# A change to a kernel

A Trainium2 kernel in raw Bass. Each change is traced through the code before it is run; then its result is given, and at the end why.

## The inputs

The reference program's inputs, by name, type and shape:

~~~text
x: float32 [8, 128, 256]
ctx_2048: float32 [8, 128, 256]
mask_Bx1x2048_fk1: float32 [8, 1, 256]
mask_BxS2_bk0: bool [8, 128]
L0_xattn_Wq: float32 [128, 128]
L0_xattn_bq: float32 [128]
L0_xattn_Wk: float32 [128, 128]
L0_xattn_bk: float32 [128]
L0_xattn_Wv: float32 [128, 128]
L0_xattn_bv: float32 [128]
L0_ffn_gate_w: float32 [256, 8]
L0_ffn_gate_b: float32 [8]
L0_ffn_w1: float32 [8, 256, 1024]
L0_ffn_b1: float32 [8, 1024]
L0_ffn_w2: float32 [8, 1024, 256]
L0_ffn_b2: float32 [8, 256]
L1_xattn_context_lens: int32 [1]
L1_xattn_Wq: float32 [256, 256]
L1_xattn_bq: float32 [256]
L1_xattn_gq: float32 [256]
L1_xattn_Wk: float32 [256, 256]
L1_xattn_bk: float32 [256]
L1_xattn_gk: float32 [256]
L1_xattn_Wv: float32 [256, 256]
L1_xattn_bv: float32 [256]
L1_xattn_Wk_img: float32 [256, 256]
L1_xattn_bk_img: float32 [256]
L1_xattn_gk_img: float32 [256]
L1_xattn_Wv_img: float32 [256, 256]
L1_xattn_bv_img: float32 [256]
L1_xattn_Wo: float32 [256, 256]
L1_xattn_bo: float32 [256]
L1_ffn_W1: float32 [1024, 256]
L1_ffn_b1: float32 [1024]
L1_ffn_W2: float32 [256, 1024]
L1_ffn_b2: float32 [256]
L1_ffn_s_act1: float32 [1]
L1_ffn_s_act2: float32 [1]
L2_xattn_Wq: float32 [256, 2048]
L2_xattn_Wk: float32 [256, 2048]
L2_xattn_Wv: float32 [256, 2048]
L2_xattn_Wo: float32 [2048, 256]
L2_ffn_W: float32 [256, 256]
L2_ffn_b: float32 [256]
L2_ffn_lora_A: float32 [8, 16, 256]
L2_ffn_lora_B: float32 [8, 256, 16]
L2_ffn_gate_w: float32 [8, 256]
L2_ffn_gate_b: float32 [8]
L3_ffn_attn_norm_w: float32 [256]
L3_ffn_q_w: float32 [2048, 256]
L3_ffn_k_w: float32 [512, 256]
L3_ffn_v_w: float32 [512, 256]
L3_ffn_o_w: float32 [256, 2048]
L3_ffn_q_norm_w: float32 [128]
L3_ffn_k_norm_w: float32 [128]
L3_ffn_ffn_norm_w: float32 [256]
L3_ffn_gate_w: float32 [8, 256]
L3_ffn_wg: float32 [8, 176, 256]
L3_ffn_wu: float32 [8, 176, 256]
L3_ffn_wd: float32 [8, 256, 176]
~~~

## The kernel

This version passes the check below. Parts that the changes do not touch are left out, as marked.

~~~python
from contextlib import ExitStack
import numpy as np
import concourse.bass as bass
from concourse import mybir
# ... lines 5 to 10 stand in the diff
B, T, D = 8, 128, 256
NT = B * T
KD = D // 128
NE = 8
H = 16
NEG = 1.0e6
F0 = 1024
FC = F0 // 128
# ... lines 19 to 23 left out
LN_FIRST = B
class Arena:
    def __init__(self, base):
        self.base, self.at = base, 0
    def view(self, shape, dtype=F32):
# ... lines 29 to 34 left out
            flat = flat.bitcast(dtype)
        if len(shape) == 2:
            return flat
        names = "abcdef"[:len(shape) - 1]
        return flat.rearrange(f"p ({' '.join(names)}) -> p {' '.join(names)}",
                              **dict(zip(names, shape[1:])))
# ... lines 41 to 47 stand in the diff
    ex = ExitStack()
    with ex:
        def sb(name, shape, dt=F32):
            return ex.enter_context(nc.sbuf_tensor(name, shape, dt))
        def sem(name):
            return ex.enter_context(nc.semaphore(name))
        P = ex.enter_context(nc.psum_tensor("P", [128, 8, 512], F32))
        X = sb("X", [128, B, D])
        XN = sb("XN", [128, B, D])
        XNT = sb("XNT", [128, KD, NT + T])
        CX = sb("CX", [128, B, D])
        CT = sb("CT", [128, KD, NT + T])
        idf = sb("idf", [128, 128])
        idb = sb("idb", [128, 128], BF16)
        ones = sb("ones", [128, 128])
# ... lines 63 to 67 left out
        big1 = sb("big1", [128, 16384])
        big2 = sb("big2", [128, 10240])
        big3 = sb("big3", [128, 10800])
        small = sb("small", [128, 4400])
        sm = Arena(small)
        ld_x, ld_c, ld_id = sem("ld_x"), sem("ld_c"), sem("ld_id")
        cst_p, cst_v = sem("cst_p"), sem("cst_v")
        ln_st, ln_mv, ln_ve, ln_rs, xn_ready = map(
            sem, ("ln_st", "ln_mv", "ln_ve", "ln_rs", "xn_ready"))
        tb_pe, tb_ev = sem("tb_pe"), sem("tb_ev")
        g_step, g_exp = sem("g_step"), sem("g_exp")
        def wait_alone(eng, signal, value):
            if not isinstance(value, int):
                eng.compute_val(value)
                eng.wait_ge(ld_id, 16)
            eng.wait_ge(signal, value)
        def ln_stats(dve, call, u, b, final=None):
            if final:
                wait_alone(dve, *final)
            dve.bn_stats(lstat[:, u, :], X[:, b, :]).then_inc(ln_st, 1)
            wait_alone(dve, ln_st, call + 1)
            dve.bn_aggr(lmv[:, u, :], lstat[:, u, :]).then_inc(ln_mv, 1)
            dve.wait_ge(ln_mv, call + 1)
            dve.tensor_scalar(lve[:, u, :], lmv[:, u, 1:2], EPS_LN, None, ALU.add).then_inc(ln_ve, 1)
        def ln_apply(dve, call, u, b):
            dve.wait_ge(ln_rs, call + 1)
            dve.tensor_scalar(XN[:, b, :], X[:, b, :], lmv[:, u, 0:1], lrs[:, u, :],
                              ALU.subtract, ALU.mult).then_inc(xn_ready, 1)
        def ln_rsqrt(pool, call, u):
            pool.wait_ge(ln_ve, call + 1)
            pool.tensor_tensor(lrs[:, u, :], lve[:, u, :], mhalf[:, 0:1], ALU.pow).then_inc(ln_rs, 1)
        def transposes_pe(pe, s, src):
            for b in range(B):
                pe.wait_ge(xn_ready, B * s + b + 1)
# ... lines 102 to 150 left out
        a_stk = [[sem(f"a_stk{p}{half}") for half in range(2)] for p in range(2)]
        a_ld0, a_ldv, a_qb, a_ve, a_ab, a_free = map(sem, ("a_ld0", "a_ldv", "a_qb", "a_ve", "a_ab", "a_free"))
        def s0_loads(sp):
# ... lines 154 to 157 left out
            sp.dma_start(X[:, 0:2, :], x_cbt[:, 0:2, :]).then_inc(a_ld0, 16)
            for dst, src in ((wqT, a_wqT), (wkT, a_wkT), (bqk[:, 0:1], a_bq), (bqk[:, 1:2], a_bk),
                             (CX[:, 0:2, :], ctx_cbt[:, 0:2, :]), (TMf[:, 0:2 * D], rows(mask_row[:, 0:2 * D]))):
                sp.dma_start(dst, src).then_inc(a_ld, 16)
            sp.dma_start(idf[:, :], ident).then_inc(ld_id, 16)
            sp.wait_ge(a_one, 1)
            sp.dma_start(SCR1, onerow).then_inc(a_exd, 16)
            sp.wait_ge(a_exs, 12)
            sp.dma_start(SCRE[:, 0], exq).then_inc(a_exd, 16)
            sp.dma_start(SCRE[:, 1], exk).then_inc(a_exd, 16)
            sp.dma_start(X[:, 2:8, :], x_cbt[:, 2:8, :]).then_inc(ld_x, 16)
            sp.dma_start(CX[:, 2:8, :], ctx_cbt[:, 2:8, :]).then_inc(ld_c, 16)
            for dst, src in ((wvT, a_wvT), (bvb, rows(a_bv)), (tmT, maskT), (selm, a_sel),
                             (TMf[:, 2 * D:], rows(mask_row[:, 2 * D:]))):
                sp.dma_start(dst, src).then_inc(a_ldv, 16)
            sp.dma_start(CT[:, :, 0:NT], ctxT.rearrange("(k p) n -> p k n", p=128)).then_inc(ld_c, 16)
            sp.wait_ge(a_exd, 48)
        def s0_stack(sp, n, half):
# ... lines 176 to 180 left out
            for i in range(3):
                q = SCR[n, i, 0].rearrange("(d h) t -> d (h t)", h=H)[:, cols]
                k = SCR[n, :, 1].rearrange("j (d h) t -> d j (h t)", h=H)[:, :, cols]
                sp.dma_start(QS[p][24 * i:24 * i + 24, h0:h0 + 8, :].rearrange("p h t -> p (h t)"),
                             q.rearrange("d (a n) -> d a n", a=1).broadcast_to([8, 3, 8 * D])).then_inc(done, 16)
                sp.dma_start(KS[p][24 * i:24 * i + 24, h0:h0 + 8, :].rearrange("p h t -> p (h t)"), k).then_inc(done, 16)
            for e, S in enumerate((QS, KS)):
                sp.dma_start(S[p][72:90, h0:h0 + 8, :], SCRE[n, e].rearrange("r (a t) -> r a t", a=1)
                             .broadcast_to([18, 8, D])).then_inc(done, 16)
        def s0_sp(sp):
            def split_out(n):
                sp.wait_ge(a_parts, n + 1)
                sp.dma_start(SCR[n].rearrange("i a c t -> c (i a) t"),
                             parts.rearrange("p i a t -> p (i a) t")).then_inc(a_scr, 16)
                sp.wait_ge(a_scr, 16 * (n + 1))
            def max_rows(n):
                sp.wait_ge(a_mtc, n + 1)
                for i in range(3):
                    sp.dma_start(QS[n % 2][90 + i:91 + i, :, :].rearrange("p h t -> p (h t)"),
                                 mTs[32 * i:32 * i + 32, :]).then_inc(a_mrow, 16)
# ... lines 201 to 203 left out
            for p in range(2):
                sp.dma_start(KS[p][90:93, :, :].rearrange("p h t -> p (h t)"), SCR1).then_inc(a_exd, 16)
            sp.wait_ge(a_exd, 80)
# ... lines 207 to 211 left out
            max_rows(0)
            for n in range(1, B):
                if n + 1 < B:
                    s0_stack(sp, n + 1, 0)
                if n + 2 < B:
                    split_out(n + 2)
# ... lines 218 to 225 stand in the diff
                if n == 0:
                    pe.wait_ge(a_ld, 96)
                else:
                    pe.wait_ge(a_qb, n)
                if n == 2:
                    pe.wait_ge(ld_c, 32)
# ... lines 232 to 242 left out
            def scores(n, h):
                if h % 8 == 0:
                    pe.wait_ge(a_stk[n % 2][h // 8], 128 * (n // 2) + 128)
# ... lines 246 to 251 left out
            def turned(n, h):
                if h == 0:
                    pe.wait_ge(a_mrow, 48 * n + 48)
                if n == 0 and h == 0:
                    pe.wait_ge(a_exd, 80)
                if n > 0 or h > 1:
                    pe.wait_ge(a_e, H * n + h - 1)
                for c in range(2):
                    t = pe.matmul(P[:, 2 + h % 2, c * D:c * D + D], KS[n % 2][0:93, h, c * 128:c * 128 + 128],
                                  QS[n % 2][0:93, h, :], start=True, stop=True)
                t.then_inc(a_p2, 1)
            def weigh(n, q):
                if q == 0:
                    pe.wait_ge(a_vp, n + 1)
# ... lines 266 to 276 left out
            def place(n):
                pe.wait_ge(a_ab, n + 1)
                if n > 0:
                    pe.wait_ge(a_o, n)
# ... lines 281 to 284 left out
                t.then_inc(a_ot, 1)
# ... lines 286 to 363 left out
        def s0_dve(dve):
            def finish(m, h):
                call = LN_FIRST + m
# ... lines 367 to 443 left out
        def s0_pool(pool):
            def split(n):
                pool.wait_ge(a_qb, n + 1)
                if n == 0:
                    pool.wait_ge(a_ld, 96)
                else:
                    pool.wait_ge(a_scr, 16 * n)
                if n == 2:
                    pool.wait_ge(a_ldv, 80)
                pool.tensor_tensor(qkf, qkb, TM[:, n:n + 1, :].broadcast_to([128, 2, D]), ALU.mult).then_inc(a_qkf, 1)
                pool.wait_ge(a_qkf, n + 1)
                pool.tensor_copy(parts[:, 0], qkf).then_inc(a_p, 1)
                pool.wait_ge(a_p, 3 * n + 1)
                pool.tensor_tensor(qkr, qkf, parts[:, 0], ALU.subtract).then_inc(a_p, 1)
                pool.wait_ge(a_p, 3 * n + 2)
                pool.tensor_copy(parts[:, 1], qkr).then_inc(a_p, 1)
                pool.wait_ge(a_p, 3 * n + 3)
                pool.tensor_tensor(parts[:, 2], qkr, parts[:, 1], ALU.subtract).then_inc(a_parts, 1)
            def scale(m):
                pool.wait_ge(a_rz, m + 1)
                pool.tensor_tensor(Rz, Rz, TM[:, m, :], ALU.mult).then_inc(a_rt, 1)
            def values(n):
# ... lines 466 to 468 left out
                if n == 0:
                    pool.wait_ge(a_zero, 2)
                    pool.wait_ge(a_ldv, 80)
                pool.tensor_tensor(Vt, Vt, bvb.rearrange("p (a d) -> p a d", a=1).broadcast_to([128, 2, 128]),
                                   ALU.add).then_inc(a_cc, 1)
                pool.wait_ge(a_cc, n + 1)
# ... lines 475 to 480 left out
                t.then_inc(a_vp, 1)
# ... lines 482 to 486 left out
            split(1)
            for n in range(B + 2):
                if n >= 2:
                    scale(n - 2)
                    ln_rsqrt(pool, LN_FIRST + n - 2, 0)
                if n < B:
# ... lines 493 to 502 stand in the diff
        LG = sm.view([128, B, NE])
        comb = sm.view([128, B, NE])
        ccomb = sm.view([128, 2, B])
        ge = sm.view([128, B, NE])
        gt = [sm.view([128, B * NE, NE]) for _ in range(2)]
        low = sm.view([128, NE * NE])
# ... lines 509 to 518 stand in the diff
                ins.then_inc(g_step, 1)
                dve.wait_ge(g_step, k[0])
            def over_e(v):
                return v.rearrange("p (b a) -> p b a", a=1).broadcast_to([128, B, NE])
            step(dve.tensor_reduce(gm[:, 0], LG, AX.X, ALU.max))
            step(dve.tensor_tensor(ge, LG, over_e(gm[:, 0]), ALU.subtract))
# ... lines 525 to 528 left out
            for b in range(B):
                o = other[:, b:b + 1, :].broadcast_to([128, NE, NE])
                for g, op in ((0, ALU.is_gt), (1, ALU.is_equal)):
                    t = dve.tensor_tensor(gt[g][:, b * NE:b * NE + NE, :], o, mine[:, b * NE:b * NE + NE, :], op)
            step(t)
            step(dve.tensor_tensor(gt[1].rearrange("p (b e) f -> p b (e f)", b=B),
                                   gt[1].rearrange("p (b e) f -> p b (e f)", b=B),
# ... lines 536 to 544 stand in the diff
            step(dve.tensor_tensor(gm[:, 1], gm[:, 1], gm[:, 2], ALU.add))
            step(dve.reciprocal(gm[:, 3], gm[:, 1]))
            step(dve.tensor_tensor(comb, comb, over_e(gm[:, 3]), ALU.mult))
        def gates_act(act, c):
            act.wait_ge(g_step, 14 * c + 2)
            act.activation(ge, ge, ACT.Exp).then_inc(g_exp, 1)
        def logits_pe(pe, c, weights, loaded, pe_done, act_done, turned):
            pe.wait_ge(loaded[0], loaded[1])
            for t in range(2):
                pe.wait_ge(tb_ev, B * (c - 1) + 4 * t + 4)
                for k in range(KD):
                    m = pe.matmul(P[0:NE, 2 + t, :], weights[:, k, :], XNT[:, k, 512 * t:512 * t + 512],
                                  start=(k == 0), stop=(k == KD - 1))
                m.then_inc(pe_done, 1)
            for b in range(B):
                pe.wait_ge(act_done, b // 4 + 1)
                m = pe.transpose(P[:, 4, b * NE:b * NE + NE], lgT[:, b * T:b * T + T], idf[0:NE, 0:NE])
            m.then_inc(turned, 1)
        def logits_act(act, pe_done, act_done):
            for t in range(2):
                act.wait_ge(pe_done, t + 1)
                act.activation(lgT[:, 512 * t:512 * t + 512], P[0:NE, 2 + t, :], ACT.Copy).then_inc(act_done, 1)
        def s1_sp0(sp):
# ... lines 568 to 687 stand in the diff
        def pairs(eng, steps):
            with eng.Fori(0, B // 2) as i:
                for step in steps:
                    for u in range(2):
                        step(u, 2 * i + u)
        def mine(n, k=1, j=None):
            return k * (n + 2) + (k if j is None else j)
        def before(n, k=1, j=None):
# ... lines 696 to 721 left out
        c_m = [sm.view([128, H]) for _ in range(2)]
        c_rzt = [sm.view([128, H]) for _ in range(2)]
        c_sst, c_vet, c_rst = (sm.view([128, 2, 2]) for _ in range(3))
        (c_ld, c_cur, c_pj, c_qkf, c_v, c_ss, c_ve, c_rs, c_qkn, c_tr, c_qkT, c_kbd, c_s, c_mx, c_sub, c_exp,
         c_t, c_PT, c_pv, c_rz, c_o, c_ot, c_oT, c_y, c_yb, c_x) = (
            sem("c_" + n) for n in ("ld cur pj qkf v ss ve rs qkn tr qkT kbd s mx sub exp t PT pv rz o ot oT y yb x"
# ... lines 728 to 733 stand in the diff
                sp.dma_start(dst, src).then_inc(c_ld, 16)
            for dst, src in ((d_w1f, d_w1.rearrange("(k p) f -> p k f", p=128)),
                             (d_w2f, d_w2.rearrange("(f p) d -> p f d", p=128))):
                sp.dma_start(dst, src).then_inc(d_ld, 16)
        def heads8(u, c):
            return P[:, 4 * u + 2:4 * u + 4, :].rearrange("p a (h t) -> p (a h) t", t=T)
        def s2_pe(pe):
# ... lines 741 to 744 left out
            def project(u, n):
                pe.wait_ge(c_cur, mine(n))
# ... lines 747 to 754 left out
            def turn(u, n):
                pe.wait_ge(c_qkn, mine(n))
                for j in range(4):
                    m = pe.transpose(P[:, 4 * u, j * T:j * T + T],
                                     c_qn[u][:, j // 2, j % 2 * 128:j % 2 * 128 + 128], idf[:, :])
                m.then_inc(c_tr, 1)
            def scores(c):
                def step(u, n):
                    pe.wait_ge(c_kbd, mine(n, 2, c + 1))
                    if c == 0:
                        pe.wait_ge(c_PT, before2(n, u))
                    else:
                        pe.wait_ge(c_sub, mine2(n, u, 1))
                    for a in range(2):
                        m = pe.matmul(P[:, 4 * u + 2 + a, :], c_qT[u][:, c, :],
                                      c_kb[u][:, c, 4 * a:4 * a + 4, :], start=True, stop=True)
                    m.then_inc(c_s, 1)
                return step
            def turn_probs(c):
                def step(u, n):
                    pe.wait_ge(c_exp, mine2(n, u, c + 1))
                    if c == 0:
                        pe.wait_ge(c_sub, mine2(n, u, 2))
                    else:
                        pe.wait_ge(c_PT, mine2(n, u, 1))
                    for h in range(8):
                        m = pe.transpose(heads8(u, c)[:, h, :], c_sc[u][:, 8 * c + h, :], idf[:, :])
                    m.then_inc(c_t, 1)
# ... lines 783 to 803 left out
        def s2_dve(dve):
# ... lines 805 to 810 left out
            def bias(u, n):
# ... lines 812 to 835 left out
                def step(u, n):
                    dve.wait_ge(c_s, mine2(n, u, c + 1))
                    mx = c_m[u][:, 8 * c:8 * c + 8]
                    dve.tensor_reduce(mx, heads8(u, c), AX.X, ALU.max).then_inc(c_mx, 1)
                    dve.wait_ge(c_mx, mine2(n, u, c + 1))
                    dve.wait_ge(c_t, before2(n, u))
                    dve.tensor_tensor(c_sc[u][:, 8 * c:8 * c + 8, :], heads8(u, c),
                                      mx.rearrange("p (h a) -> p h a", a=1).broadcast_to([128, 8, T]),
                                      ALU.subtract).then_inc(c_sub, 1)
# ... lines 845 to 883 left out
                def step(u, n):
                    act.wait_ge(c_sub, mine2(n, u, c + 1))
                    h = c_sc[u][:, 8 * c:8 * c + 8, :]
                    act.activation(h, h, ACT.Exp, scale=0.25).then_inc(c_exp, 1)
                return step
            def copy_probs(c):
                def step(u, n):
                    act.wait_ge(c_t, mine2(n, u, c + 1))
                    act.wait_ge(c_pv, before(n))
                    act.activation(c_pt[u][:, 8 * c:8 * c + 8, :], heads8(u, c), ACT.Copy).then_inc(c_PT, 1)
# ... lines 894 to 899 left out
            def step(u, n):
                wait_alone(pool, sem_used, before(n))
                pool.tensor_copy(xt[u], XNT[:, :, bass.ds(n * T, T)])
                pool.tensor_copy(ct[u], CT[:, :, bass.ds(n * T, T)]).then_inc(sem_cur, 1)
# ... lines 904 to 937 left out
        def s3_dve(dve):
            k = [0]
            def step(ins):
                k[0] += 1
                ins.then_inc(d_st, 1)
                dve.wait_ge(d_st, k[0])
# ... lines 944 to 967 left out
            def bias(b, inv, scale, a, r, m, s):
# ... lines 969 to 1205 left out
        def s5_pe(pe):
# ... lines 1207 to 1217 left out
            def turn(u, n):
                pe.wait_ge(f_c, mine(n))
                pe.wait_ge(f_T, before(n))
                pe.transpose(P[:, u, 0:128], f_xc[u], idf[:, :]).then_inc(f_t, 1)
# ... lines 1222 to 1289 left out
        def s6_pe(pe):
# ... lines 1291 to 1300 left out
            def turn(u, n):
                pe.wait_ge(m_pn, mine(n))
                pe.wait_ge(m_T, before(n))
                pe.transpose(P[:, 2 + u, 0:T], m_t[u], idf[:, :]).then_inc(m_tr, 1)
# ... lines 1305 to 1322 left out
        def s6_dve(dve):
# ... lines 1324 to 1331 left out
            def mask_mul(u, n):
                dve.wait_ge(m_sc, mine(n))
                dve.wait_ge(m_exp, before(n))
                dve.scalar_tensor_tensor(out=m_s[u], in0=P[:, 4 + u, 0:T], scalar=1.0 / 16.0,
                                         in1=m_mul[:, bass.ds(n * T, T)], op0=ALU.mult, op1=ALU.mult).then_inc(m_a, 1)
            def mask_add(u, n):
                dve.wait_ge(m_a, mine(n))
                dve.tensor_tensor(m_s[u], m_s[u], m_add[:, bass.ds(n * T, T)], ALU.add).then_inc(m_b, 1)
            def maximum(u, n):
                dve.wait_ge(m_b, mine(n))
                dve.tensor_reduce(m_mx[u], m_s[u], AX.X, ALU.max, negate=True).then_inc(m_max, 1)
# ... lines 1343 to 1345 left out
            def valid(u, n):
                dve.wait_ge(m_rz, mine(n))
                dve.tensor_tensor(m_r[u], m_r[u], m_val[:, bass.ds(n, 1)], ALU.mult).then_inc(m_rv, 1)
# ... lines 1349 to 1351 left out
            def add(u, n):
                dve.wait_ge(m_y, mine(n))
                dve.tensor_tensor(slot_of(X, n), slot_of(X, n), P[:, 6 + u, 0:D], ALU.add).then_inc(m_x, 1)
# ... lines 1355 to 1358 left out
        def s6_pool(pool):
            pool.sem_inc(m_cur, 2)
            pool.wait_ge(tb_ev, 6 * B)
            def get(u, n):
                wait_alone(pool, m_sc, before(n))
                pool.tensor_copy(m_xt[u], XNT[:, :, bass.ds(n * T, T)]).then_inc(m_cur, 1)
# ... lines 1365 to 1384 left out
        h_pq, h_pkv, h_qt, h_kt, h_s, h_t, h_pv, h_y, i_lg, i_lt, i_up, i_dn = pe_again = (
            a_qk, a_p1, a_p2, a_pv, a_v, a_mt, a_ot, c_pj, c_tr, c_s, c_t, c_pv)
        (h_tab, h_h2, h_r1, h_qrd, h_k1, h_k2, h_krd, h_vs, h_max, h_bias, h_rz, h_pn, h_oT, h_hid, h_x,
         i_LG, i_a, i_acc) = dve_again = (
            a_zero, a_one, a_max, a_m, a_x, a_mp, a_mtc, a_exs, a_free, a_rz, a_o, a_tmq, c_qkf, c_v, c_qkn,
            c_kbd, c_mx, c_sub)
# ... lines 1391 to 1397 stand in the diff
                eng.sem_clear(s)
        def s7_sp(sp):
            for dst, src in ((h_an, rows(h_norm)), (h_fn, rows(i_norm)), (h_qw, rows(h_qn)), (h_kw, rows(h_kn)),
                             (h_c, h_cos), (h_sn, h_sin), (h_ca, causal)):
                sp.dma_start(dst, src).then_inc(h_lt, 16)
            sp.wait_ge(xn_ready, 6 * B)
            for dst, src in ((h_wks, h_wk), (h_wvs, h_wv), (h_wqs, h_wq)):
                sp.dma_start(dst, src.rearrange("(k p) n -> p k n", p=128)).then_inc(h_ld, 16)
            sp.dma_start(h_wos, h_wo.rearrange("(h p) d -> p h d", p=128)).then_inc(h_ld, 16)
        def s7_pe(pe):
            for signal in (h_pq, h_pkv, h_qt, h_kt, h_s, h_t, h_pv, h_y):
                pe.sem_inc(signal, 1)
# ... lines 1410 to 1428 left out
            def turn(bank, src, done):
                for j in range(4):
                    t = pe.transpose(P[:, bank, j * T:j * T + T], src[:, j, :], idf[:, :])
                t.then_inc(done, 1)
# ... lines 1433 to 1550 left out
        def s7_dve(dve):
# ... lines 1552 to 1565 left out
            def rotate(bank, C, S, done):
                src = P[:, bank, :].rearrange("p (j d) -> p j d", j=4)
# ... lines 1568 to 1690 left out
        def s8_pe(pe):
            transposes_pe(pe, 8, XN)
            logits_pe(pe, 8, i_gs, (i_ld, 16), i_lg, i_lgT, i_lt)
            def up(r, q, u):
                for c in range(2):
                    if not (isinstance(r, int) and r == 0):
                        pe.wait_ge(i_a, 2 * r + c - 1)
                    for bank, w in ((c, i_wgs), (2 + c, i_wus)):
                        for k in range(KD):
                            m = pe.matmul(P[:, bank, :], w[u][:, k, 128 * c:128 * c + 128],
                                          XNT[:, k, 512 * (q % 2):512 * (q % 2) + 512], start=(k == 0),
                                          stop=(k == KD - 1))
                    m.then_inc(i_up, 1)
            def down(r, q):
                for t in range(4):
                    pe.wait_ge(i_acc, B + 4 * r + t - 1)
                    for c in range(2):
                        if t == 0:
                            pe.wait_ge(i_a, 2 * r + c + 1)
                        m = pe.matmul(P[:, 6 + t % 2, 0:D], i_as[q % 2][c][:, t * T:t * T + T], i_wds[q // 2][:, c, :],
                                      start=(c == 0), stop=(c == 1))
                    m.then_inc(i_dn, 1)
# ... lines 1713 to 1715 left out
            def body(i, last):
                for q in range(4):
                    r = 4 * i + q
                    if not (last and q == 3):
                        if q == 1:
                            pe.wait_ge(i_w[1], 64 * i + 64)
                        if q == 3:
                            pe.wait_ge(i_w[0], 64 * i + 128)
                        up(r + 1, (q + 1) % 4, (q + 1) % 4 // 2)
                    down(r, q)
            experts(pe, body)
        def s8_act(act):
# ... lines 1728 to 1730 left out
            def body(i, last):
                for q in range(4):
                    r = 4 * i + q
                    for c in range(2):
                        act.wait_ge(i_up, 2 * r + c + 1)
                        act.activation(i_si[c], P[:, c, :], ACT.Silu).then_inc(i_sl, 1)
            experts(act, body)
        def s8_dve(dve):
# ... lines 1739 to 1748 left out
            def body(i, last):
# ... lines 1750 to 1769 left out
        def s8_pool(pool):
            pool.wait_ge(g_step, 42)
            def body(i, last):
                for u in range(2):
                    wait_alone(pool, i_acc, 16 * i + 8 * u + 1)
                    pool.tensor_copy(ccomb[:, u, :], comb[:, :, bass.ds(2 * i + u, 1)].rearrange("p b a -> p (b a)")
                                     if not isinstance(i, int) else comb[:, :, 2 * i + u]).then_inc(i_cc, 1)
# ... lines 1777 to 1779 left out
        def _(sp):
# ... lines 1781 to 1791 left out
            for half in range(2):
                sp.wait_ge(i_acc, B + 60 + 4 * half)
                sp.dma_start(out[4 * half:4 * half + 4].rearrange("b c t -> c b t"),
                             X[:, 4 * half:4 * half + 4, :]).then_inc(ld_x, 16)
            sp.wait_ge(ld_x, 48)
        @block.gpsimd
        def _(pool):
            pool.memset(mhalf[:, :], -0.5).then_inc(cst_p, 1)
            pool.memset(ones[:, :], 1.0).then_inc(cst_p, 1)
# ... lines 1801 to 1825 left out
        def _(dve):
            dve.wait_ge(a_ld0, 16)
            ln_stats(dve, 0, 0, 0)
            ln_stats(dve, 1, 1, 1)
            ln_apply(dve, 0, 0, 0)
            ln_apply(dve, 1, 1, 1)
            s0_masks(dve)
            dve.wait_ge(ld_x, 16)
            for b in range(2, B):
                ln_stats(dve, b, b % 2, b)
                if b > 2:
                    ln_apply(dve, b - 1, (b - 1) % 2, b - 1)
            ln_apply(dve, B - 1, (B - 1) % 2, B - 1)
            dve.memset(XNT[:, :, NT:], 0.0)
            dve.memset(CT[:, :, NT:], 0.0)
            dve.wait_ge(ld_id, 16)
            dve.tensor_copy(idb[:, :], idf[:, :]).then_inc(cst_v, 1)
            s0_dve(dve)
            s1_dve(dve)
            s2_dve(dve)
            s3_dve(dve)
            s4_dve(dve)
# ... lines 1848 to 1864 left out
def _layout(i):
# ... lines 1866 to 1868 left out
    row = lambda v: c(v.reshape(1, -1))
    f = {k: np.asarray(v) for k, v in i.items()}
    m = f["mask_Bx1x2048_fk1"]
    sel = np.zeros((128, 4, 128), np.float32)
# ... lines 1873 to 1879 left out
    ang = np.outer(t, freq.astype(np.float32)).astype(np.float32)
    cos, sin = np.cos(ang), np.sin(ang)
    wT = lambda w: c(w.T)
    out = {
        "x": f["x"], "ctx": f["ctx_2048"], "ctxT": c(f["ctx_2048"].reshape(NT, D).T),
        "mask": c(m.reshape(B, D)), "maskT": c(m.reshape(B, 2, 128).transpose(2, 0, 1)),
# ... lines 1886 to 1893 stand in the diff
        "c_bv": row(f["L1_xattn_bv_img"]), "c_wo": f["L1_xattn_Wo"], "c_bo": row(f["L1_xattn_bo"]),
        "head16": np.repeat(np.eye(8, dtype=np.float32), 16, 0),
        "d_w1": wT(f["L1_ffn_W1"]), "d_b1": col(f["L1_ffn_b1"]), "d_w2": wT(f["L1_ffn_W2"]), "d_b2": row(f["L1_ffn_b2"]),
        "d_s1": row(f["L1_ffn_s_act1"]), "d_s2": row(f["L1_ffn_s_act2"]),
        "e_wq": f["L2_xattn_Wq"], "e_wk": f["L2_xattn_Wk"], "e_wv": f["L2_xattn_Wv"], "e_wo": f["L2_xattn_Wo"],
        "f_w": c(np.concatenate([f["L2_ffn_W"].T, f["L2_ffn_lora_A"].reshape(128, D).T, f["L2_ffn_gate_w"].T], 1)),
# ... lines 1900 to 1924 left out
~~~

## The check

Each version is built for the chip and then run in the instruction-level simulator with its race detector on. The run must end, and the outputs must be finite and agree with the reference within bounds. A version can fail by a data race, a semaphore race, a deadlock, NaN or inf, wrong values, a read of memory that it has not written, or a refusal by the build. The simulator fills memory that was never written with NaN and refuses most reads of bytes that still belong to an earlier tile.

## Change 1, to the kernel above

~~~diff
--- before.py
+++ after.py
@@ -5,6 +5,8 @@
 F32 = mybir.dt.float32
 BF16 = mybir.dt.bfloat16
 U8 = mybir.dt.uint8
+U32 = mybir.dt.uint32
+I32 = mybir.dt.int32
 ALU = mybir.AluOpType
 ACT = mybir.ActivationFunctionType
 AX = mybir.AxisListType
@@ -41,7 +43,7 @@
 def rows(ap, n=128):
     return ap.broadcast_to([n, ap.shape[-1]])
 def build(nc, x, ctx, ctxT, mask, maskT, kvmask, a_wqT, a_wkT, a_wvT, a_bq, a_bk, a_bv, a_sel,
-          b_gate, b_gateb, b_w1, b_b1, b_w2, b_b2, c_w, c_bqk, c_gqk, c_bv, c_wo, c_bo, head16,
+          b_gate, b_gateb, b_w1, b_w2, b_b2, b_upper, b_steps, c_w, c_bqk, c_gqk, c_bv, c_wo, c_bo, head16,
           d_w1, d_b1, d_w2, d_b2, d_s1, d_s2, e_wq, e_wk, e_wv, e_wo,
           f_w, f_bias, f_lb, h_norm, h_wq, h_wk, h_wv, h_wo, h_qn, h_kn, h_cos, h_sin,
           i_norm, i_gate, i_wg, i_wu, i_wd, ident, lower, causal, out):
@@ -218,8 +220,6 @@
                 max_rows(n)
                 if n + 1 < B:
                     s0_stack(sp, n + 1, 1)
-                if n in (2, 4):
-                    s1_weights(sp, n // 2 - 1, n // 2 - 1)
         def s0_pe(pe):
             def project(n):
                 pe.wait_ge(xn_ready, n + 1)
@@ -493,10 +493,15 @@
                     values(n)
                 if n + 2 < B:
                     split(n + 2)
-        w1s = [big1[:, 2048 * u:2048 * u + 2048].rearrange("p (k f) -> p k f", k=KD) for u in range(2)]
-        w2s = [big1[:, 4096 + 2048 * u:6144 + 2048 * u].rearrange("p (f d) -> p f d", f=FC) for u in range(2)]
-        hT = [big1[:, 8192 + 4096 * u:12288 + 4096 * u].rearrange("p (f t) -> p f t", f=FC) for u in range(2)]
-        b1s = [sm.view([128, FC]) for _ in range(2)]
+        NB = 2 * NT // 128 + NE - 1
+        w1x = [big1[:, 2056 * u:2056 * u + 2056] for u in range(3)]
+        w2x = [big1[:, 6168 + 2048 * u:8216 + 2048 * u].rearrange("p (f d) -> p f d", f=FC) for u in range(3)]
+        hT = [big1[:, 12312 + 1024 * u:13336 + 1024 * u].rearrange("p (f t) -> p f t", f=FC) for u in range(2)]
+        GA, GB = (big1[:, 2048 * u:2048 * u + 2048].rearrange("p (b d) -> p b d", b=B) for u in range(2))
+        b2a = Arena(big2)
+        xg = [b2a.view([128, D]) for _ in range(4)]
+        xgT = [b2a.view([128, KD, 128]) for _ in range(2)]
+        ysb = [b2a.view([128, D]) for _ in range(NB)]
         gw = sm.view([128, KD, NE])
         gbb = sm.view([128, NE])
         lgT = big3[0:NE, 0:NT]
@@ -509,10 +514,28 @@
         gm = sm.view([128, 4, B])
         combT = big3[0:NE, NT:2 * NT]
         b2w = big3[0:NE, 2 * NT:2 * NT + D]
-        (b_ld, b_lg, b_lgT, b_lt, b_LG, b_cT, b_cTs, b_up, b_h, b_dn, b_acc, b_cc) = (
-            sem("b_" + n) for n in "ld lg lgT lt LG cT cTs up h dn acc cc".split())
-        b_w = [sem("b_w0"), sem("b_w1")]
-        def gates(dve, c, on_exp, with_all):
+        upper = b2a.view([128, 128])
+        steps = b2a.view([128, NE + NB])
+        sel, posm, hit = (b2a.view([128, B, NE]) for _ in range(3))
+        nb8, lowb = (b2a.view([128, NE, NE]) for _ in range(2))
+        nb, base = b2a.view([128, NE]), b2a.view([128, NE])
+        pA, pS, pB, wA, wB = (b2a.view([128, B]) for _ in range(5))
+        iA, iB = (b2a.view([128, B]).bitcast(U32) for _ in range(2))
+        ends = b2a.view([1, NB, NE])
+        ebf = b2a.view([1, NB])
+        eb = b2a.view([1, NB]).bitcast(I32)
+        XG = nc.dram_tensor("moe_x", (NB * 128, D), F32, kind="Internal").ap()
+        YG = nc.dram_tensor("moe_y", (NB * 128, D), F32, kind="Internal").ap()
+        (b_ld, b_lg, b_lgT, b_lt, b_LG, b_cT, b_cTs, b_up, b_h, b_dn, b_acc) = (
+            sem("b_" + n) for n in "ld lg lgT lt LG cT cTs up h dn acc".split())
+        b_w = [sem("b_w0"), sem("b_w1"), sem("b_w2")]
+        b_rank, b_tr, b_pos, b_y, b_xt = a_mt, a_ot, a_m, a_o, a_x
+        RANK0, TR0, POS0, Y0, XT0 = B, B, 3 * B, B, B
+        b_sc = a_scr
+        b_xg, XG0 = [a_stk[0][0], a_stk[0][1], a_stk[1][0], a_stk[1][1]], 128 * (B // 2)
+        b_ys, YS0 = a_mrow, 48 * B
+        b_ga = (a_ld, a_msk, a_exd, a_ld0)
+        def gates(dve, c, on_exp, with_all, chosen=None):
             k = [14 * c]
             def step(ins):
                 k[0] += 1
@@ -536,9 +559,10 @@
                                    low.rearrange("p (a n) -> p a n", a=1).broadcast_to([128, B, NE * NE]), ALU.mult))
             step(dve.tensor_tensor(gt[0], gt[0], gt[1], ALU.add))
             cf = comb.rearrange("p b e -> p (b e)")
+            best = comb if chosen is None else chosen
             step(dve.tensor_reduce(cf, gt[0], AX.X, ALU.add))
-            step(dve.tensor_scalar(cf, cf, 1.5, None, ALU.is_lt))
-            step(dve.tensor_tensor(comb, comb, ge, ALU.mult))
+            step(dve.tensor_scalar(best.rearrange("p b e -> p (b e)"), cf, 1.5, None, ALU.is_lt))
+            step(dve.tensor_tensor(comb, best, ge, ALU.mult))
             step(dve.tensor_reduce(gm[:, 1], comb, AX.X, ALU.add))
             step(dve.tensor_reduce(gm[:, 2], ge, AX.X, ALU.add))
             step(dve.tensor_scalar(gm[:, 2], gm[:, 2], 1e-9 if with_all else 0.0, None, ALU.mult))
@@ -568,120 +592,203 @@
             for dst, src in ((gw, b_gate.rearrange("(k p) e -> p k e", p=128)), (gbb, rows(b_gateb)),
                              (low, rows(lower))):
                 sp.dma_start(dst, src).then_inc(b_ld, 16)
-        def s1_weights(sp, u, e):
-            sp.dma_start(w1s[u], b_w1[e].rearrange("(k p) f -> p k f", p=128)).then_inc(b_w[u], 16)
-            sp.dma_start(w2s[u], b_w2[e].rearrange("(f p) d -> p f d", p=128)).then_inc(b_w[u], 16)
-            sp.dma_start(b1s[u], b_b1[e]).then_inc(b_w[u], 16)
         def s1_sp(sp):
-            sp.wait_ge(xn_ready, 2 * B)
-            sp.dma_start(b2w, b_b2).then_inc(b_ld, 16)
-            with sp.Fori(0, 3) as i:
-                for u in range(2):
-                    wait_alone(sp, b_dn, B + 16 * i + 8 * u + 8)
-                    s1_weights(sp, u, 2 * i + 2 + u)
+            def weights1(j, e):
+                sp.dma_start(w1x[j % 3], b_w1[bass.ds(e, 1)].rearrange("a p n -> p (a n)")).then_inc(b_w[j % 3], 16)
+            def weights2(j, e):
+                sp.dma_start(w2x[j % 3], b_w2[bass.ds(e, 1)].rearrange("a p (f d) -> p (a f) d", f=FC)).then_inc(
+                    b_w[j % 3], 16)
+            def block_in(j):
+                if j >= 4:
+                    sp.wait_ge(b_tr, TR0 + j - 3)
+                sp.dma_start(xg[j % 4], XG[128 * j:128 * j + 128, :]).then_inc(b_xg[j % 4], 16)
+            sp.wait_ge(b_pos, POS0 + 8)
+            e = [sp.value_load(eb[0:1, j:j + 1], min_val=0, max_val=NE - 1) for j in range(NB)]
+            for j in range(3):
+                weights1(j, e[j])
+                weights2(j, e[j])
+            sp.wait_ge(b_pos, POS0 + 9)
+            sp.wait_ge(b_sc, 16 * 16)
+            for j in range(4):
+                block_in(j)
+            for j in range(NB):
+                if j + 3 < NB:
+                    sp.wait_ge(b_up, FC * (j + 1))
+                    weights1(j + 3, e[j + 3])
+                if j + 4 < NB:
+                    block_in(j + 4)
+                if j + 3 < NB:
+                    sp.wait_ge(b_dn, B + j + 1)
+                    weights2(j + 3, e[j + 3])
+                sp.wait_ge(b_y, Y0 + j + 1)
+                sp.dma_start(YG[128 * j:128 * j + 128, :], ysb[j]).then_inc(b_ys, 16)
         def experts(eng, body):
             with eng.Fori(0, 3) as i:
                 body(i, False)
             body(3, True)
         def s1_pe(pe):
             transposes_pe(pe, 1, XN)
-            logits_pe(pe, 1, gw, (b_ld, 64), b_lg, b_lgT, b_lt)
+            logits_pe(pe, 1, gw, (b_ld, 96), b_lg, b_lgT, b_lt)
+            pe.wait_ge(g_step, 7)
+            seen = sel.rearrange("p b e -> p (b e)")
+            pe.matmul(P[:, 7, 0:B * NE], upper, seen, start=True, stop=False)
+            for b in range(B - 1):
+                m = pe.matmul(P[:, 7, NE * b + NE:B * NE].rearrange("p (b e) -> p b e", e=NE), ones[:, :],
+                              sel[:, b:b + 1, :].broadcast_to([128, B - 1 - b, NE]), start=False, stop=(b == B - 2))
+            for b in range(B):
+                m = pe.matmul(P[:, 6, 0:NE], ones[:, :], sel[:, b, :], start=(b == 0), stop=(b == B - 1))
+            m.then_inc(b_rank, 1)
             pe.wait_ge(g_step, 14)
             for b in range(B):
-                m = pe.transpose(P[0:NE, 5 + b // 4, b % 4 * T:b % 4 * T + T], comb[:, b, :], idf[:, :])
+                m = pe.transpose(P[0:NE, 5 - b // 4, b % 4 * T:b % 4 * T + T], comb[:, b, :], idf[:, :])
             m.then_inc(b_cT, 1)
             pe.wait_ge(b_cTs, 1)
             for b in range(B):
                 if b >= 2:
                     pe.wait_ge(b_acc, b - 1)
                 pe.matmul(P[:, 2 + b % 2, 0:D], combT[:, b * T:b * T + T], b2w, start=True, stop=True).then_inc(b_dn, 1)
-            def up(r, q, e_u):
+            def turn(j):
+                pe.wait_ge(b_xg[j % 4], XG0 + 16 * (j // 4) + 16)
+                if j >= 2:
+                    pe.wait_ge(b_xt, XT0 + j - 1)
+                for k in range(KD):
+                    m = pe.transpose(P[:, 4 + j % 2, k * 128:k * 128 + 128], xg[j % 4][:, k * 128:k * 128 + 128], idf[:, :])
+                m.then_inc(b_tr, 1)
+            def up(j):
+                pe.wait_ge(b_w[j % 3], 32 * (j // 3) + 32)
+                pe.wait_ge(b_xt, XT0 + j + 1)
+                if j == 0:
+                    pe.wait_ge(b_cTs, 1)
+                if j >= 2:
+                    pe.wait_ge(b_h, FC * (j - 1))
                 for f in range(FC):
-                    if not (isinstance(r, int) and r == 0 and f < 2):
-                        pe.wait_ge(b_h, 8 * r + f - 1)
                     for k in range(KD):
-                        m = pe.matmul(P[:, f % 2, :], w1s[e_u][:, k, f * 128:f * 128 + 128],
-                                      XNT[:, k, 512 * (q % 2):512 * (q % 2) + 512], start=(k == 0), stop=(k == KD - 1))
+                        m = pe.matmul(P[:, 2 * (j % 2) + f // 4, f % 4 * 128:f % 4 * 128 + 128],
+                                      w1x[j % 3][:, k * F0 + f * 128:k * F0 + f * 128 + 128], xgT[j % 2][:, k, :],
+                                      start=(k == 0), stop=(k == KD - 1))
                     m.then_inc(b_up, 1)
-            def down(r, q):
-                for t in range(4):
-                    pe.wait_ge(b_acc, B + 4 * r + t - 1)
-                    for f in range(FC):
-                        if t == 0:
-                            pe.wait_ge(b_h, 8 * r + f + 1)
-                        m = pe.matmul(P[:, 6 + t % 2, 0:D], hT[q % 2][:, f, t * T:t * T + T], w2s[q // 2][:, f, :],
-                                      start=(f == 0), stop=(f == FC - 1))
-                    m.then_inc(b_dn, 1)
-            pe.wait_ge(b_w[0], 48)
-            up(0, 0, 0)
-            def body(i, last):
-                for q in range(4):
-                    r = 4 * i + q
-                    if not (last and q == 3):
-                        if q == 1:
-                            pe.wait_ge(b_w[1], 48 * i + 48)
-                        if q == 3:
-                            pe.wait_ge(b_w[0], 48 * i + 96)
-                        up(r + 1, (q + 1) % 4, (q + 1) % 4 // 2)
-                    down(r, q)
-            experts(pe, body)
+            def down(j):
+                if j == 0:
+                    pe.wait_ge(b_pos, POS0 + 4)
+                if j >= 2:
+                    pe.wait_ge(b_y, Y0 + j - 1)
+                for f in range(FC):
+                    pe.wait_ge(b_h, FC * j + f + 1)
+                    m = pe.matmul(P[:, 6 + j % 2, 0:D], hT[j % 2][:, f, :], w2x[j % 3][:, f, :],
+                                  start=(f == 0), stop=(f == FC - 1))
+                m.then_inc(b_dn, 1)
+            pe.wait_ge(b_acc, B)
+            turn(0)
+            turn(1)
+            up(0)
+            for j in range(NB):
+                if j + 2 < NB:
+                    turn(j + 2)
+                if j + 1 < NB:
+                    up(j + 1)
+                down(j)
         def s1_act(act):
             transposes_act(act, 1)
             logits_act(act, b_lg, b_lgT)
             gates_act(act, 0)
             act.wait_ge(b_cT, 1)
-            act.activation(combT.rearrange("e (a t) -> e a t", a=2), P[0:NE, 5:7, :], ACT.Copy).then_inc(b_cTs, 1)
-            def body(i, last):
-                for q in range(4):
-                    r = 4 * i + q
-                    for f in range(FC):
-                        act.wait_ge(b_up, 8 * r + f + 1)
-                        if f == 0:
-                            act.wait_ge(b_dn, B + 4 * r - 4)
-                        act.activation(hT[q % 2][:, f, :], P[:, f % 2, :], ACT.Gelu_apprx_tanh,
-                                       bias=b1s[q // 2][:, f:f + 1]).then_inc(b_h, 1)
-            experts(act, body)
+            for half in range(2):
+                t = act.activation(combT[:, 512 * half:512 * half + 512], P[0:NE, 5 - half, :], ACT.Copy)
+            t.then_inc(b_cTs, 1)
+            for j in range(NB):
+                for f in range(FC):
+                    act.wait_ge(b_up, FC * j + f + 1)
+                    if f == 0 and j >= 2:
+                        act.wait_ge(b_dn, B + j - 1)
+                    act.activation(hT[j % 2][:, f, :], P[:, 2 * (j % 2) + f // 4, f % 4 * 128:f % 4 * 128 + 128],
+                                   ACT.Gelu_apprx_tanh, bias=w1x[j % 3][:, 2 * F0 + f:2 * F0 + f + 1]).then_inc(b_h, 1)
         def s1_dve(dve):
             dve.wait_ge(b_lt, 1)
-            dve.wait_ge(b_ld, 64)
+            dve.wait_ge(b_ld, 96)
             dve.tensor_tensor(LG, P[:, 4, 0:B * NE].rearrange("p (b e) -> p b e", b=B),
                               gbb.rearrange("p (a e) -> p a e", a=1).broadcast_to([128, B, NE]), ALU.add).then_inc(b_LG, 1)
             dve.wait_ge(b_LG, 1)
-            gates(dve, 0, True, False)
+            gates(dve, 0, True, False, sel)
+            k = [POS0]
+            def step(ins):
+                k[0] += 1
+                ins.then_inc(b_pos, 1)
+                dve.wait_ge(b_pos, k[0])
+            def over_b(v):
+                return v.rearrange("p (b a) -> p b a", a=1).broadcast_to([128, B, NE])
+            def over_e(v):
+                return v.rearrange("p (a e) -> p a e", a=1).broadcast_to([v.shape[0], B, NE])
+            dve.wait_ge(b_rank, RANK0 + 1)
+            dve.wait_ge(b_ld, 96)
+            step(dve.tensor_tensor(nb8, P[:, 6, 0:NE].rearrange("p (e a) -> p e a", a=1).broadcast_to([128, NE, NE]),
+                                   over_e(steps[:, 0:NE]), ALU.is_gt))
+            step(dve.tensor_reduce(nb, nb8, AX.X, ALU.add))
+            step(dve.tensor_tensor(lowb, low.rearrange("p (e f) -> p e f", e=NE), over_e(nb), ALU.mult))
+            step(dve.tensor_reduce(base, lowb, AX.X, ALU.add))
+            dve.tensor_tensor(nb, nb, base, ALU.add)
+            step(dve.scalar_tensor_tensor(out=posm, in0=over_e(base), scalar=128.0,
+                                          in1=P[:, 7, 0:B * NE].rearrange("p (b e) -> p b e", b=B),
+                                          op0=ALU.mult, op1=ALU.add))
+            dve.tensor_tensor(ends, nb[0:1].rearrange("p (a e) -> p a e", a=1).broadcast_to([1, NB, NE]),
+                              steps[0:1, NE:NE + NB].rearrange("p (j a) -> p j a", a=1).broadcast_to([1, NB, NE]),
+                              ALU.is_le)
+            step(dve.tensor_tensor(posm, posm, sel, ALU.mult))
+            dve.tensor_reduce(ebf, ends, AX.X, ALU.add)
+            dve.tensor_reduce(pS, posm, AX.X, ALU.add)
+            step(dve.tensor_reduce(pA, posm, AX.X, ALU.max))
+            dve.tensor_copy(iA, pA)
+            dve.tensor_tensor(pB, pS, pA, ALU.subtract)
+            step(dve.tensor_scalar(eb, ebf, float(NE - 1), None, ALU.min))
+            step(dve.tensor_copy(iB, pB))
+            for p, w in ((pA, wA), (pB, wB)):
+                step(dve.tensor_tensor(hit, posm, over_b(p), ALU.is_equal))
+                step(dve.tensor_tensor(hit, hit, comb, ALU.mult))
+                step(dve.tensor_reduce(w, hit, AX.X, ALU.add))
             for b in range(B):
                 dve.wait_ge(b_dn, b + 1)
                 dve.tensor_tensor(X[:, b, :], X[:, b, :], P[:, 2 + b % 2, 0:D], ALU.add).then_inc(b_acc, 1)
-            def body(i, last):
-                for q in range(4):
-                    r = 4 * i + q
-                    for t in range(4):
-                        tile = 4 * (q % 2) + t
-                        dve.wait_ge(b_dn, B + 4 * r + t + 1)
-                        if t == 0:
-                            dve.wait_ge(b_cc, 2 * i + q // 2 + 1)
-                            dve.wait_ge(b_acc, B + 4 * r)
-                        dve.scalar_tensor_tensor(out=X[:, tile, :], in0=P[:, 6 + t % 2, 0:D],
-                                                 scalar=ccomb[:, q // 2, tile:tile + 1], in1=X[:, tile, :],
-                                                 op0=ALU.mult, op1=ALU.add).then_inc(b_acc, 1)
-            experts(dve, body)
-            dve.wait_ge(b_acc, B + 64)
-            close_stage(dve, 1)
-        def s1_pool(pool):
-            pool.wait_ge(g_step, 14)
-            def body(i, last):
-                for u in range(2):
-                    wait_alone(pool, b_acc, 16 * i + 8 * u + 1)
-                    pool.tensor_copy(ccomb[:, u, :], comb[:, :, bass.ds(2 * i + u, 1)].rearrange("p b a -> p (b a)")
-                                     if not isinstance(i, int) else comb[:, :, 2 * i + u]).then_inc(b_cc, 1)
-            experts(pool, body)
-            close_stage_pool(pool, 1)
-        def close_stage(dve, s):
+            def turned(j):
+                dve.wait_ge(b_tr, TR0 + j + 1)
+                if j >= 2:
+                    dve.wait_ge(b_up, FC * (j - 1))
+                dve.tensor_copy(xgT[j % 2].rearrange("p k t -> p (k t)"), P[:, 4 + j % 2, 0:D]).then_inc(b_xt, 1)
+            turned(0)
+            turned(1)
+            for j in range(NB):
+                if j + 2 < NB:
+                    turned(j + 2)
+                dve.wait_ge(b_dn, B + j + 1)
+                dve.tensor_copy(ysb[j], P[:, 6 + j % 2, 0:D]).then_inc(b_y, 1)
             for b in range(B):
-                call = LN_FIRST + B * s + b
-                ln_stats(dve, call, b % 2, b)
+                dve.wait_ge(b_ga[b // 2], 64)
+                dve.scalar_tensor_tensor(out=X[:, b, :], in0=GA[:, b, :], scalar=wA[:, b:b + 1], in1=X[:, b, :],
+                                         op0=ALU.mult, op1=ALU.add).then_inc(b_acc, 1)
+                dve.wait_ge(b_acc, B + 2 * b + 1)
+                dve.scalar_tensor_tensor(out=X[:, b, :], in0=GB[:, b, :], scalar=wB[:, b:b + 1], in1=X[:, b, :],
+                                         op0=ALU.mult, op1=ALU.add).then_inc(b_acc, 1)
+                call = LN_FIRST + B + b
+                ln_stats(dve, call, b % 2, b, (b_acc, B + 2 * b + 2))
                 if b > 0:
                     ln_apply(dve, call - 1, (b - 1) % 2, b - 1)
-            ln_apply(dve, LN_FIRST + B * s + B - 1, (B - 1) % 2, B - 1)
+            ln_apply(dve, LN_FIRST + 2 * B - 1, (B - 1) % 2, B - 1)
+        def s1_pool(pool):
+            pool.wait_ge(b_pos, POS0 + 9)
+            for signal in (b_sc, *b_ga):
+                pool.sem_clear(signal)
+            for b in range(B):
+                for i in (iA, iB):
+                    pool.indirect_dma_start(XG, bass.IndirectOffsetOnAxis(ap=i[:, b:b + 1], axis=0),
+                                            XN[:, b, :], None).then_inc(b_sc, 16)
+            pool.wait_ge(b_ys, YS0 + 16 * NB)
+            for b in range(B):
+                signal = b_ga[b // 2]
+                for i, G in ((iA, GA), (iB, GB)):
+                    pool.indirect_dma_start(G[:, b, :], None, YG,
+                                            bass.IndirectOffsetOnAxis(ap=i[:, b:b + 1], axis=0)).then_inc(signal, 16)
+                if b >= 3:
+                    ln_rsqrt(pool, LN_FIRST + B + b - 3, (b - 3) % 2)
+            for b in range(B - 3, B):
+                ln_rsqrt(pool, LN_FIRST + B + b, b % 2)
         def close_stage_pool(pool, s):
             for b in range(B):
                 ln_rsqrt(pool, LN_FIRST + B * s + b, b % 2)
@@ -728,6 +835,8 @@
                                     "").split())
         def s2_sp(sp):
             sp.wait_ge(xn_ready, 2 * B)
+            for dst, src in ((b2w, b_b2), (upper, b_upper), (steps, rows(b_steps))):
+                sp.dma_start(dst, src).then_inc(b_ld, 16)
             for dst, src in ((cw, c_w.rearrange("(k p) n -> p k n", p=128)),
                              (cwo, c_wo.rearrange("(k p) n -> p k n", p=128)), (cbqk, rows(c_bqk)),
                              (cgqk, rows(c_gqk)), (cbv, rows(c_bv)), (cbo, rows(c_bo)), (hm, head16)):
@@ -1391,7 +1500,7 @@
         h_qss, h_kss, h_qT, h_kT, h_exp, h_PT, h_yss, i_lgT, i_sl = act_again = (
             a_e, c_ss, c_qkT, c_exp, c_PT, c_oT, b_lgT, b_cTs, b_h)
         h_cA, h_cB, h_qve, h_rqs, h_kve, h_rks, h_yve, h_yrs, i_cc = pool_again = (
-            a_qkf, a_vp, a_p, a_parts, a_cc, c_cur, c_ve, c_rs, b_cc)
+            a_qkf, a_vp, a_p, a_parts, a_cc, c_cur, c_ve, c_rs, a_rt)
         h_ld, h_lt, h_s0, h_v0, h_r0, i_ld, i_z = map(sem, ("h_ld", "h_lt", "h_s0", "h_v0", "h_r0", "i_ld", "i_z"))
         def again(eng, sems):
             for s in sems:
@@ -1886,8 +1995,13 @@
         "kvmask": c(f["mask_BxS2_bk0"]).reshape(1, NT),
         "a_wqT": c(f["L0_xattn_Wq"][dh].T), "a_wkT": c(f["L0_xattn_Wk"][dh].T), "a_wvT": wT(f["L0_xattn_Wv"]),
         "a_sel": sel, "a_bq": col(f["L0_xattn_bq"][dh]), "a_bk": col(f["L0_xattn_bk"][dh]), "a_bv": row(f["L0_xattn_bv"]),
-        "b_gate": f["L0_ffn_gate_w"], "b_gateb": row(f["L0_ffn_gate_b"]), "b_w1": f["L0_ffn_w1"],
-        "b_b1": c(f["L0_ffn_b1"].reshape(NE, FC, 128).transpose(0, 2, 1)), "b_w2": f["L0_ffn_w2"], "b_b2": f["L0_ffn_b2"],
+        "b_gate": f["L0_ffn_gate_w"], "b_gateb": row(f["L0_ffn_gate_b"]),
+        "b_w1": c(np.concatenate([
+            f["L0_ffn_w1"].reshape(NE, KD, 128, F0).transpose(0, 2, 1, 3).reshape(NE, 128, KD * F0),
+            f["L0_ffn_b1"].reshape(NE, FC, 128).transpose(0, 2, 1)], 2)),
+        "b_w2": c(f["L0_ffn_w2"].reshape(NE, FC, 128, D).transpose(0, 2, 1, 3).reshape(NE, 128, FC * D)),
+        "b_b2": f["L0_ffn_b2"], "b_upper": np.triu(np.ones((128, 128), np.float32), 1),
+        "b_steps": row(np.concatenate([128.0 * np.arange(NE), np.arange(2 * NT // 128 + NE - 1)]).astype(np.float32)),
         "c_w": c(np.concatenate([f["L1_xattn_Wq"], f["L1_xattn_Wk_img"], f["L1_xattn_Wv_img"]], 1)),
         "c_bqk": row(np.concatenate([f["L1_xattn_bq"], f["L1_xattn_bk_img"]])),
         "c_gqk": row(np.concatenate([f["L1_xattn_gq"], f["L1_xattn_gk_img"]])),
~~~

### Trace

1. Hunks in order.
- U32 and I32 are added, `b_b1` goes, and `b_upper` and `b_steps` come in.
- `s1_weights` leaves the stage 0 SP loop.
- New views: w1x (3 × 2056), w2x (3 × 2048) and hT in big1; xg, xgT, ysb and the index tables in big2.
- DRAM gains `moe_x` and `moe_y` (2944 rows each); stage 0 semaphores are reused under b_ names.
- `gates` can write `chosen`.
- `s1_sp`, `s1_pe`, `s1_act`, `s1_dve` and `s1_pool` are rewritten as a routed expert loop of NB = 23 blocks.
- The load of b2w moves to `s2_sp`, with new loads of upper and steps.
- `i_cc` becomes `a_rt`, and the host layout packs w1 with b1.

2. Space. big1: 3·2056 = 6168, then 6144 → 12312, then 2·1024 → 14360 of 16384. big2: 1024 + 512 + 5888 = 7424, and the tables bring it to about 8205 of 10240 floats. Whether stage 2 weights loaded early share big2 depends on left-out lines.

3. `b_ld`. Three loads in stage 1 and three in `s2_sp` give 6·16 = 96, the value waited for. `s1_sp` blocks on `b_pos`, so `s2_sp` must be issued first. The call order is left out; no verdict rests on it.

4. Is `g_step` 7 right for `sel`? Counting back from 14: mult 14, reciprocal 13, add 12, scale 11, reduces 10 and 9, comb 8, `is_lt` 7. The PE wait `g_step, 7` covers the write of `sel`. `gates` still makes 14 steps.

5. Rank arithmetic. `upper` is strictly upper, so bank 7 holds earlier tokens of the tile; the ones-matmuls with start=False add the counts of earlier tiles. Bank 6 holds the totals. nb = ceil(count/128), base is the sum over lower experts, and ebf, the sum over ends, counts finished experts. The block total is at most 16 + 7 = 23. If pB is 0, `hit` also matches unselected slots, but the product with `comb` is zero there.

6. `b_pos` chain. eb is step 8, matching SP's `POS0 + 8`; iB is step 9, matching Pool's `POS0 + 9`. Instructions without an increment (nb add, ends, ebf, pS, iA, pB) each have a later DVE increment and wait before their readers. Vector's queue is strict FIFO, and an intervening operation is present. `down(1)` writes bank 7, which step 5 reads. It follows `turn(0)`, hence b_xg, b_sc, Pool and POS0+9, so it is ordered.

7. Clears. Pool clears b_sc, then b_ga, before its scatters. The old a_scr is 16·8 = 128, below SP's 256, so SP's wait can be met only by increments after the clear. DVE's `b_ga` waits of 64 come after `b_dn` of all blocks, which follow the scatter, so old values such as a_ld = 96 cannot meet them.

8. Bank use of `up`. The removed code used bank `f % 2` and waited `b_h, 8 * r + f - 1` before each f. The new code writes `P[:, 2 * (j % 2) + f // 4, f % 4 * 128:...]` and waits on `b_h` only once, when j >= 2. For j = 0, f = 0..3 all lie in bank 0 and f = 4..7 in bank 1. After f = 0, `m.then_inc(b_up, 1)` gives 1. ACT waits `b_up, FC * j + f + 1` = 1 and reads P[:, 0, 0:128].

Does anything hold PE from f = 1, which writes P[:, 0, 128:256]? Inside the loop there is no wait at all, so PE writes bank 0 while ACT reads bank 0, all four quadrants on both sides. The Trainium skill's PSUM page says the collision goes by bank and quadrant even at disjoint columns, raises an error and gives wrong reads. The same holds for j = 1 (banks 2, 3), for j = 10 (banks 0, 1) and for j = 22. Only f = 3 and f = 7 finish their bank before ACT is released to them. This is an unordered pair in every block.

9. Reuse of w1x. ACT takes `bias=w1x[j % 3][:, 2 * F0 + f:...]`. SP waits `b_up, FC * (j + 1)` and then issues `weights1(j + 3)`, which overwrites all 2056 columns of w1x[j % 3].
- For j = 0, b_up = 8 releases both ACT's f = 7 gelu (reading column 2055) and SP's DMA over w1x[0].
- Could another SP wait cover b_h = 8? Before that point in trip 0 SP has waited in `s1_sp` only on b_pos and b_sc. In a middle trip, j = 10, the latest is `b_y` for block 9, which follows b_h 80, not 88. Nothing orders ACT's bias reads before the DMA write.
- The last such trip is j = 19, identical. This is a second data race.
- `weights2` does wait `b_dn, B + j + 1` and is safe.

10. Padding rows. The scatters write 2048 of the 2944 rows of XG, while `block_in` loads all 128 rows of every block, and no printed line fills XG. At least 896 rows are read unwritten. In exact arithmetic an odd row stays in its own column of xgT and its own row of ysb, and the gathers skip it. If the transposes or a finiteness check see NaN, it would be reported as NaN or as an unwritten read. It is a real second hazard.

11. Other rings.
- xg: block_in(j) for j >= 4 waits TR0 + j − 3, so block 4 waits for the turn of block 0.
- xgT waits for up(j−2) through b_up.
- hT waits on b_dn B + j − 1.
- Banks 6 and 7 wait on b_y.
- GA and GB overlay w1x after b_ys reaches YS0 + 23·16, past all up and down work.
- The 23 `value_load` registers stay live; no printed line gives a limit.

12. Weighing. The ACT read of a bank that PE is still filling begins at f = 0 of block 0 and has no ordering on any schedule; the bias overwrite follows at the end of that block. Both are unordered accesses to one memory. The unwritten XG rows could be reported sooner, but that depends on how internal DRAM is filled and checked. The forecast is that the race detector stops this version on unordered accesses.

Verdict before the run: it fails with a data race (chance of passing: 5 in 100).

### Result

The version produced NaN or inf.

~~~text
NonfiniteError: moe_x has 30208 nan elements, 92.1875%
~~~

## Trying a fix

Step 10 found this fault: 30208 elements are 118 rows of 256, in a 32768-element `block_in` load of `moe_x`, so only 10 rows were scattered. `XG` needs finite rows before the scatters. Step 9's bias overwrite is unordered too, so SP waits on `b_h`.

~~~diff
--- before.py
+++ after.py
@@ -609,10 +609,10 @@
                 weights2(j, e[j])
             sp.wait_ge(b_pos, POS0 + 9)
-            sp.wait_ge(b_sc, 16 * 16)
+            sp.wait_ge(b_sc, 16 * (NB + 16))
             for j in range(4):
                 block_in(j)
             for j in range(NB):
                 if j + 3 < NB:
-                    sp.wait_ge(b_up, FC * (j + 1))
+                    sp.wait_ge(b_h, FC * (j + 1))
                     weights1(j + 3, e[j + 3])
                 if j + 4 < NB:
@@ -777,4 +777,9 @@
                 pool.sem_clear(signal)
             for b in range(B):
+                if b == 0:
+                    for j in range(NB):
+                        pool.dma_start(XG[128 * j:128 * j + 128, :].rearrange("p (k t) -> p k t", k=KD),
+                                       XNT[:, :, NT:]).then_inc(b_sc, 16)
+                    pool.wait_ge(b_sc, 16 * NB)
                 for i in (iA, iB):
                     pool.indirect_dma_start(XG, bass.IndirectOffsetOnAxis(ap=i[:, b:b + 1], axis=0),
~~~

Pool copies the zero tail of `XNT` into all 23 blocks and waits for 368 before it scatters; SP then waits for 624, so every row it loads is finite. The tail is written before `b_pos` moves. The `b_h` wait depends on nothing that SP has yet to issue. The risks are the bank sharing of step 8, which stays and may be reported, and faults later in the kernel that the NaN hid. Chance of passing: 70 in 100.

The patched version failed with a data race.

~~~text
PsumBankConflict: PSUM bank conflict (core 0): Activation READ(P) and the earlier PE WRITE(P) both use PSUM bank 0, partitions 0-31, and nothing orders them: the earlier instruction is PE instruction #912 and engine Activation is only synchronized with PE instructions through #906. Two engines may not access one 2048-byte PSUM bank within the same 32-partition quadrant at the same time, reads included and whether or not their bytes overlap (here partitions 0-127 on PE and 0-127 on Activation): the bank is one single-ported RAM per partition and the hardware does not arbitrate. On trn2 the NEFF runs to completion and NRT reports TRAINIUM_NC_ERROR_TYPE_PSUM_COLLISION (NRT_EXEC_COMPLETED_WITH_ERR, code 1004), a colliding read can return corrupted data and a colliding Activation or DVE write is mostly dropped; measured for every pairing of a PE write, an Activation read or write and a DVE read or write in one block, clean across quadrants and across banks. Order the two with a semaphore wait, or put them on different banks. (neuron-cc's scheduler fences such pairs, in a pass concourse do
~~~

### A second try, on top of the first

The first try's fault is gone: the NaN report no longer appears, and the bank sharing that step 8 of the trace found now shows. Activation reads bank 0 on all partitions while PE instruction 912 writes it, and Activation is ordered only through 906. In `up(0)`, f = 0 to 3 share bank 0; each `b_up` releases one gelu, while PE goes straight on to the next f. The bank index `f // 4`, and the loss of the wait on `b_h` before each f, set this off. This repair keeps each matmul off a bank whose read is pending. Alternating banks by `f % 2` lets one matmul pair run beside the read of the previous chunk; from f = 2 on PE waits for `b_h` `FC * j + f - 1`, which counts the read of chunk f - 2. The eight chunks keep separate columns. The message is cut at its end.

~~~diff
--- before.py
+++ after.py
@@ -663,6 +663,8 @@
                     pe.wait_ge(b_h, FC * (j - 1))
                 for f in range(FC):
+                    if f >= 2:
+                        pe.wait_ge(b_h, FC * j + f - 1)
                     for k in range(KD):
-                        m = pe.matmul(P[:, 2 * (j % 2) + f // 4, f % 4 * 128:f % 4 * 128 + 128],
+                        m = pe.matmul(P[:, 2 * (j % 2) + f % 2, f // 2 * 128:f // 2 * 128 + 128],
                                       w1x[j % 3][:, k * F0 + f * 128:k * F0 + f * 128 + 128], xgT[j % 2][:, k, :],
                                       start=(k == 0), stop=(k == KD - 1))
@@ -701,5 +703,5 @@
                     if f == 0 and j >= 2:
                         act.wait_ge(b_dn, B + j - 1)
-                    act.activation(hT[j % 2][:, f, :], P[:, 2 * (j % 2) + f // 4, f % 4 * 128:f % 4 * 128 + 128],
+                    act.activation(hT[j % 2][:, f, :], P[:, 2 * (j % 2) + f % 2, f // 2 * 128:f // 2 * 128 + 128],
                                    ACT.Gelu_apprx_tanh, bias=w1x[j % 3][:, 2 * F0 + f:2 * F0 + f + 1]).then_inc(b_h, 1)
         def s1_dve(dve):
~~~

Chunks f and f + 1 now lie in different banks, and chunk f + 2 waits until chunk f has been read; blocks of one parity are held apart by the wait that was there. The new wait cannot close a cycle: the gelus of block j need at most `down(j - 2)`, which PE issues before `up(j)`. Banks 4 to 7 are guarded by `b_xt` and `b_y`. What remains is a fault later in the kernel that this one hid. Chance of passing: 77 in 100.

The patched version passed the check.

The run confirms that the zero fill and the rotated banks pass together; the patched version was not run on a chip. The bank patch cures the collision: `b_h` now orders each read before PE returns to that bank. From the third chunk of a block on, PE now waits for the gelu of the chunk two before; in the failed version it could issue all eight chunks with no such wait. The wait in `weights1`'s path orders the bias reads, but no run tested it alone. That the tail of `XNT` stays zero is likely; it rests on left-out lines.

## Why change 1 failed

Two rules decide the case. The first is the check's own: the simulator fills memory never written with NaN. `XG` has 23·128 = 2944 rows, and the scatters write 8 tiles × 2 indices × 128 = 2048, so 896 rows, padding and any unused blocks, had no value when `block_in` loaded them. Before the change each expert ran over the `NT` token columns of `XNT`, which hold no padding.

The second rule is in the Trainium skill's PSUM page: two engines may not use one bank in the same quadrant at once, reads included. The removed `up` kept it with `f % 2` and a wait on `b_h` before each f, except the first two of round 0, which had no earlier gelu to wait for.

On a chip the collision raises an error and can corrupt the read. Harm from the padding is unclear: the gathers fetch only indexed rows, so finite leftovers would do nothing; whether a leftover NaN or inf would spread through the transpose was not run.

The trace in hindsight. Step 10 found the first fault: "The scatters write 2048 of the 2944 rows of XG". Step 12 then put it second because it "depends on how internal DRAM is filled and checked". The check had already settled that: unwritten memory is NaN, and a version can fail by NaN or by a read of unwritten memory.

The order in the code also pointed this way. SP issues `block_in(0)` to `block_in(3)` behind the scatters, and `up(0)` runs only after `turn(0)` and `turn(1)`. The loads of blocks 0 and 1 therefore precede the matmuls of step 8 and the overwrite of step 9, and a partial block among these two would be met before either. Blocks 2 and 3 are issued by SP at the same point, but `up(0)` does not wait for them.

Step 10's claim that an odd row "stays in its own column of xgT" holds for finite values, but was not shown for NaN through the transpose.

Step 8 was right about the collision, and the second run reported it once the rows were filled. Its words "before each f" for the removed wait pass over the exception for f < 2 in round 0, which does not change its finding. Step 9 was never reported: the first try ordered its accesses before any run got that far. The code supports it, since ACT's bias read and SP's overwrite were released by the same `b_up` count.

To carry over. When a dense loop is replaced by scatter into padded blocks, count the rows written against the rows loaded; if padding is loaded unfilled, rank the NaN by when that load happens, ahead of races in later compute. Those races remain faults and need their own repair.
